# A change to a kernel

A Trainium2 kernel in Tile for eight cores. Each change is traced through the code before it is run; then its result is given, and at the end why.

## The inputs

From the reference program:

~~~python
kernel_name = 'mk_adj_resnorm_d2_adj_256_227f5c'
def setup_float32(seed: int = 0):
    np.random.seed(seed)
    _w = jnp.asarray
    def _rec_inputs():
        import jax
        import jax.numpy as jnp
        _gk = jax.random.key(0)
        x = -0.0003929 + 0.9999 * jax.random.normal(jax.random.fold_in(_gk, 1), (8, 2048, 256), jnp.float32)
        _w = (1.0 + jnp.arange(2048, dtype=jnp.float32)) ** -0.5
        _w = _w / _w.mean()
        _pij = jnp.clip(0.00195312 * _w[:, None] * _w[None, :], 0.0, 1.0)
        _a = jax.random.uniform(jax.random.fold_in(_gk, 2), (2048, 2048)) < _pij
        _a = jnp.logical_or(_a, jnp.swapaxes(_a, -1, -2))
        _a = jnp.logical_or(_a, jnp.eye(2048, dtype=bool))
        _af = _a.astype(jnp.float32)
        _af = _af * jax.random.uniform(jax.random.fold_in(_gk, 3), (2048, 2048), jnp.float32, 0.05, 1)
        adj = _af
        return x, adj
    x, adj = _rec_inputs()
    def _L0_gnn_setup():
        import jax, jax.numpy as jnp
        import numpy as np
        EPS = 1e-05
        def _batchnorm(x, gamma, beta):
            mu = jnp.mean(x, axis=0)
            var = jnp.var(x, axis=0)
            return (x - mu) * jax.lax.rsqrt(var + EPS) * gamma + beta
        key = jax.random.key(0)
        ks = jax.random.split(key, 4)
        b, n, d, h, o = (32, 2048, 256, 512, 256)
        features = jax.random.normal(ks[0], (b, n, d), dtype=jnp.float32)
        A = jax.random.uniform(ks[1], (n, n), dtype=jnp.float32)
        lim1 = float(np.sqrt(6.0 / (d + h)))
        W1 = jax.random.uniform(ks[2], (h, d), minval=-lim1, maxval=lim1, dtype=jnp.float32)
        b1 = jnp.zeros((h,), jnp.float32)
        lim2 = float(np.sqrt(6.0 / (h + o)))
        W2 = jax.random.uniform(ks[3], (o, h), minval=-lim2, maxval=lim2, dtype=jnp.float32)
        b2 = jnp.zeros((o,), jnp.float32)
        g1 = jnp.ones((h,), jnp.float32)
        be1 = jnp.zeros((h,), jnp.float32)
        g2 = jnp.ones((o,), jnp.float32)
        be2 = jnp.zeros((o,), jnp.float32)
        return {'features': features, 'A': A, 'W1': W1, 'b1': b1, 'g1': g1, 'be1': be1, 'W2': W2, 'b2': b2, 'g2': g2, 'be2': be2}
    _L0_gnn_all = _L0_gnn_setup()
    _L0_gnn_in = {k: v for k, v in _L0_gnn_all.items() if k in ('W1', 'b1', 'g1', 'be1', 'W2', 'b2', 'g2', 'be2', )}
    del _L0_gnn_all
    def _L1_gnn_setup():
        import jax, jax.numpy as jnp
        import numpy as np
        B, N, IN_DIM, OUT_DIM, H = (2, 4096, 256, 256, 4)
        HEAD_DIM = OUT_DIM // H
        EDGE_P = 0.01
        key = jax.random.key(0)
        k1, k2, k3 = jax.random.split(key, 3)
        h = jax.random.normal(k1, (B, N, IN_DIM), dtype=jnp.float32)
        W = jax.random.normal(k2, (IN_DIM, 3 * OUT_DIM), dtype=jnp.float32) / np.sqrt(IN_DIM)
        adj = (jax.random.uniform(k3, (N, N)) < EDGE_P).astype(jnp.float32)
        adj = jnp.maximum(adj, jnp.eye(N, dtype=jnp.float32))
        return {'h': h, 'W': W, 'adj': adj}
    _L1_gnn_all = _L1_gnn_setup()
    _L1_gnn_in = {k: v for k, v in _L1_gnn_all.items() if k in ('W', )}
    del _L1_gnn_all
    return {
        "x": x,
        "adj": adj,
        "L0_gnn_W1": _L0_gnn_in["W1"],
        "L0_gnn_b1": _L0_gnn_in["b1"],
        "L0_gnn_g1": _L0_gnn_in["g1"],
        "L0_gnn_be1": _L0_gnn_in["be1"],
        "L0_gnn_W2": _L0_gnn_in["W2"],
        "L0_gnn_b2": _L0_gnn_in["b2"],
        "L0_gnn_g2": _L0_gnn_in["g2"],
        "L0_gnn_be2": _L0_gnn_in["be2"],
        "L1_gnn_W": _L1_gnn_in["W"],
    }
def setup_inputs():
    return {k: jnp.asarray(v).astype(jnp.bfloat16) for k, v in setup_float32(0).items()}
~~~

## The kernel

This version passes the check below.

~~~python
import concourse.bass as bass
from concourse import mybir
FP = mybir.dt.float32
BF = mybir.dt.bfloat16
AF = mybir.ActivationFunctionType
ALU = mybir.AluOpType
AX = mybir.AxisListType
GROUPS = [list(range(8))]
EPS = 1e-5
N = 2048
D = 256
NT = 16
def input_shard_spec():
    return {}
def bc(ap, axis, shape):
    return ap.unsqueeze(axis).to_broadcast(shape)
def after(tc, inst, other, why):
    tc.add_manual_dep(inst.ins, other.ins.name,
                      mybir.DependencyInfo(mybir.DependencyClass.Sync, mybir.DependencyReason.DATA), reason=why)
def kernel(tc, ins, outs):
    nc = tc.nc
    V, S, G, T, SY = nc.vector, nc.scalar, nc.gpsimd, nc.tensor, nc.sync
    x, adj, out = ins["x"], ins["adj"], outs[0]
    W1, W2, W = ins["L0_gnn_W1"], ins["L0_gnn_W2"], ins["L1_gnn_W"]
    cpool = tc.alloc_tile_pool(name="const", bufs=1)
    early = tc.alloc_tile_pool(name="early", bufs=1)
    S.preload_act_table_set("natural_log_exp_and_others")
    pid = SY.partition_id()
    vpid = V.partition_id()
    sh = [early.tile([128, N], BF, name=f"sh{s}") for s in range(2)]
    adjv = adj.rearrange("(p r s) m -> p r s m", r=8, s=2)
    for s in range(2):
        SY.dma_start(out=sh[s][:], in_=adjv[:, bass.ds(pid, 1), s, :].rearrange("p r m -> p (r m)"))
    xb, xlds = [], []
    for b in range(8):
        t = early.tile([128, NT, D], BF, name=f"x{b}")
        xlds.append(SY.dma_start(out=t[:], in_=x[b].rearrange("(p t) d -> p t d", t=NT)))
        xb.append(t)
        if b == 1:
            xown = cpool.tile([128, 8, 2, D], BF, name="xown")
            xv = x.rearrange("b (p r s) d -> p b r (s d)", r=8, s=2)
            lown = SY.dma_start(out=xown[:].rearrange("p b s d -> p b (s d)"),
                                in_=xv[:, :, bass.ds(pid, 1), :].rearrange("p b r f -> p b (r f)"))
            xlds.append(lown)
    for i in range(2, len(xlds)):
        after(tc, xlds[i], xlds[i - 2], "few loads in flight")
    idf = cpool.tile([128, 128], FP, name="idf")
    G.memset(idf[:], 1.0)
    G.affine_select(out=idf[:], in_=idf[:], compare_op=ALU.is_equal, fill=0.0, base=0,
                    pattern=[[-1, 128]], channel_multiplier=1)
    ones = cpool.tile([128, 128], BF, name="ones")
    V.memset(ones[:], 1.0)
    idb = cpool.tile([128, 128], BF, name="idb")
    V.tensor_copy(out=idb[:], in_=idf[:])
    epsc = cpool.tile([128, 1], FP, name="epsc")
    V.memset(epsc[:], EPS)
    onec = cpool.tile([128, 1], FP, name="onec")
    V.memset(onec[:], 1.0)
    sel = {}
    for k in (16, 8, 4):
        sel[k] = cpool.tile([8 * k, k], FP, name=f"sel{k}")
        V.tensor_reduce(out=sel[k][:], in_=idf[0:8 * k, 0:8 * k].rearrange("p (r k) -> p k r", k=k), axis=AX.X, op=ALU.add)
    w1n = early.tile([128, 4, D], BF, name="w1n")
    G.dma_start(out=w1n[:], in_=W1.rearrange("(b p) d -> p b d", p=128))
    w2n = early.tile([128, 2, 512], BF, name="w2n")
    G.dma_start(out=w2n[:], in_=W2.rearrange("(b p) h -> p b h", p=128))
    wq = cpool.tile([128, 2, 768], BF, name="wq")
    G.dma_start(out=wq[:], in_=W.rearrange("(k p) c -> p k c", p=128))
    gb1 = cpool.tile([128, 2, 4], BF, name="gb1")
    G.dma_start(out=gb1[:, 0, :], in_=ins["L0_gnn_g1"].rearrange("(b p) -> p b", p=128))
    G.dma_start(out=gb1[:, 1, :], in_=ins["L0_gnn_be1"].rearrange("(b p) -> p b", p=128))
    gb2 = cpool.tile([128, 2, 2], BF, name="gb2")
    G.dma_start(out=gb2[:, 0, :], in_=ins["L0_gnn_g2"].rearrange("(b p) -> p b", p=128))
    G.dma_start(out=gb2[:, 1, :], in_=ins["L0_gnn_be2"].rearrange("(b p) -> p b", p=128))
    mask = cpool.tile([128, NT, 256], BF, name="mask")
    ATs = early.tile([128, NT, 256], BF, name="ATs")
    w1t = early.tile([128, 2, 512], BF, name="w1t")
    w2t = early.tile([128, 4, D], BF, name="w2t")
    st1 = cpool.tile([128, 4, 4, 6], FP, name="st1")
    st2 = cpool.tile([128, 2, 4, 6], FP, name="st2")
    ps1 = tc.alloc_tile_pool(name="ps1", bufs=1, space=bass.MemoryType.PSUM)
    def gather_sum(pl, k, name):
        pt = ps1.tile([k, 128], FP, name=f"{name}_pt", tag="misc", bufs=2)
        T.transpose(pt[:], pl, idf[:])
        mine = cpool.tile([k, 128], FP, name=f"{name}_mine")
        V.tensor_copy(out=mine[:], in_=pt[:])
        every = cpool.tile([8 * k, 128], FP, name=f"{name}_every")
        with tc.collective(replica_groups=GROUPS, shared_outs=[every[:]], sems=1) as cc:
            (recv,) = cc.sems
            inc = cc.remote_dma_broadcast_einops(every[:], mine[:], remote_sem=recv, repeat="R p f -> S (R p) f")
            trig = cc.last_trigger
            cc.wait_inc(recv, inc, acquire=[every[:]])
        tot = ps1.tile([128, k], FP, name=f"{name}_tot", tag="misc", bufs=2)
        T.matmul(tot[:], lhsT=every[:], rhs=sel[k][:], start=True, stop=True)
        return tot, trig
    shv = [sh[s][:].rearrange("q (p t) -> q t p", t=NT) for s in range(2)]
    rs = cpool.tile([128, 2], FP, name="rs")
    S.activation(ATs[:, 0:8, :].rearrange("p a b -> p (a b)"), sh[0][:], AF.Copy, accum_out=rs[:, 0:1])
    V.tensor_reduce(out=rs[:, 1:2], in_=sh[1][:], axis=AX.X, op=ALU.add)
    dg = cpool.tile([128, 2, 128], FP, name="dg")
    for s in range(2):
        V.tensor_tensor(out=dg[:, s, :],
                        in0=sh[s][:].rearrange("q (p r u) -> q u r p", r=8, u=2)[:, s, bass.ds(vpid, 1), :].rearrange("q r p -> q (r p)"),
                        in1=idf[:], op=ALU.mult)
    dsum = cpool.tile([128, 2], FP, name="dsum")
    V.tensor_reduce(out=dsum[:], in_=dg[:], axis=AX.X, op=ALU.add)
    V.tensor_tensor(out=rs[:], in0=rs[:], in1=dsum[:], op=ALU.subtract)
    cs = ps1.tile([128, 16], FP, name="cs", tag="misc", bufs=2)
    for t in range(NT):
        for s in range(2):
            T.matmul(cs[:, t:t + 1], lhsT=shv[s][:, t, :], rhs=ones[:, 0:1], start=(s == 0), stop=(s == 1))
    pl0 = cpool.tile([128, 16], FP, name="pl0")
    V.tensor_copy(out=pl0[:], in_=cs[:])
    V.tensor_tensor(out=pl0[:, bass.ds(vpid * 2, 2)], in0=pl0[:, bass.ds(vpid * 2, 2)], in1=rs[:], op=ALU.add)
    deg, trig = gather_sum(pl0[:], 16, "deg")
    for ld in xlds[2:4]:
        after(tc, ld, trig, "the exchange goes ahead of the bulk loads")
    dinv = cpool.tile([128, 16], FP, name="dinv")
    S.activation(dinv[:], deg[:], AF.Ln, bias=onec[:])
    S.activation(dinv[:], dinv[:], AF.Exp, scale=-0.5)
    for q in range(4):
        p = ps1.tile([128, 4, 256], BF, name="trp", tag="tr", bufs=2)
        for i in range(4):
            for s in range(2):
                T.transpose(p[:, i, s * 128:(s + 1) * 128], shv[s][:, 4 * q + i, :], idb[:])
        (V.tensor_copy if q % 2 == 0 else S.copy)(out=mask[:, 4 * q:4 * q + 4, :], in_=p[:])
    for b in range(4):
        p = ps1.tile([128, 2, 128], BF, name="wtp", tag="tr", bufs=2)
        for k in range(2):
            T.transpose(p[:, k, :], w1n[:, b, k * 128:(k + 1) * 128], idb[:])
        S.copy(out=w1t[:, :, b * 128:(b + 1) * 128], in_=p[:])
    for b in range(2):
        p = ps1.tile([128, 4, 128], BF, name="wtp2", tag="tr", bufs=2)
        for k in range(4):
            T.transpose(p[:, k, :], w2n[:, b, k * 128:(k + 1) * 128], idb[:])
        S.copy(out=w2t[:, :, b * 128:(b + 1) * 128], in_=p[:])
    for t in range(NT):
        V.tensor_scalar(out=ATs[:, t, :], in0=mask[:, t, :], scalar1=dinv[:, t:t + 1], scalar2=None, op0=ALU.mult)
    down = cpool.tile([128, 2], FP, name="down")
    V.tensor_copy(out=down[:], in_=dinv[:, bass.ds(vpid * 2, 2)])
    dgi = cpool.tile([128, 2, 128], BF, name="dgi")
    for s in range(2):
        V.tensor_scalar(out=dgi[:, s, :], in0=idb[:], scalar1=down[:, s:s + 1], scalar2=None, op0=ALU.mult)
    dbp = ps1.tile([128, 256], FP, name="dbp", tag="misc", bufs=2)
    T.matmul(dbp[:], lhsT=ones[:], rhs=dgi[:].rearrange("p a b -> p (a b)"), start=True, stop=True)
    dbc = cpool.tile([128, 256], FP, name="dbc")
    V.tensor_copy(out=dbc[:], in_=dbp[:])
    h, oT = [], []
    for c in range(4):
        agg = early.tile([128, 2, 2, 256], BF, name="agg", tag="agg", bufs=2)
        for bb in range(2):
            b = 2 * c + bb
            p = ps1.tile([128, 2, 256], FP, name="aggp", tag="agg", bufs=2)
            for d in range(2):
                for t in range(NT):
                    T.matmul(p[:, d, :], lhsT=xb[b][:, t, d * 128:(d + 1) * 128], rhs=ATs[:, t, :], start=(t == 0), stop=False)
                for s in range(2):
                    T.matmul(p[:, d, s * 128:(s + 1) * 128], lhsT=xown[:, b, s, d * 128:(d + 1) * 128], rhs=dgi[:, s, :],
                             start=False, stop=(s == 1))
            V.tensor_tensor(out=agg[:, :, bb, :], in0=p[:], in1=bc(dbc[:], 1, [128, 2, 256]), op=ALU.mult)
        h.append(early.tile([128, 4, 512], BF, name=f"h{c}"))
        for hb in range(4):
            p = ps1.tile([128, 512], FP, name="hp", tag="h", bufs=2)
            for k in range(2):
                T.matmul(p[:], lhsT=w1t[:, k, hb * 128:(hb + 1) * 128], rhs=agg[:, k, :, :].rearrange("p a b -> p (a b)"),
                         start=(k == 0), stop=(k == 1))
            S.copy(out=h[c][:, hb, :], in_=p[:])
            V.bn_stats(out=st1[:, hb, c, :], in_=p[:])
    V.tensor_scalar(out=mask[:], in0=mask[:], scalar1=0.0, scalar2=None, op0=ALU.not_equal)
    def bn_coeffs(st, nb, gb, name):
        mv = cpool.tile([128, nb, 2], FP, name=f"{name}_mv")
        for b in range(nb):
            V.bn_aggr(out=mv[:, b, :], in_=st[:, b, :, :])
        pl = cpool.tile([128, 2, nb], FP, name=f"{name}_pl")
        V.tensor_copy(out=pl[:, 0, :], in_=mv[:, :, 0])
        V.tensor_tensor(out=pl[:, 1, :], in0=mv[:, :, 0], in1=mv[:, :, 0], op=ALU.mult)
        V.tensor_tensor(out=pl[:, 1, :], in0=pl[:, 1, :], in1=mv[:, :, 1], op=ALU.add)
        tot, _ = gather_sum(pl[:].rearrange("p a b -> p (a b)"), 2 * nb, name)
        m = cpool.tile([128, 2, nb], FP, name=f"{name}_m")
        V.tensor_scalar(out=m[:].rearrange("p a b -> p (a b)"), in0=tot[:], scalar1=0.125, scalar2=None, op0=ALU.mult)
        var = cpool.tile([128, nb], FP, name=f"{name}_var")
        V.tensor_tensor(out=var[:], in0=m[:, 0, :], in1=m[:, 0, :], op=ALU.mult)
        V.tensor_tensor(out=var[:], in0=m[:, 1, :], in1=var[:], op=ALU.subtract)
        sc = cpool.tile([128, nb], FP, name=f"{name}_sc")
        S.activation(sc[:], var[:], AF.Ln, bias=epsc[:])
        S.activation(sc[:], sc[:], AF.Exp, scale=-0.5)
        V.tensor_tensor(out=sc[:], in0=sc[:], in1=gb[:, 0, :], op=ALU.mult)
        sf = cpool.tile([128, nb], FP, name=f"{name}_sf")
        V.tensor_tensor(out=sf[:], in0=m[:, 0, :], in1=sc[:], op=ALU.mult)
        V.tensor_tensor(out=sf[:], in0=gb[:, 1, :], in1=sf[:], op=ALU.subtract)
        return sc, sf
    sc1, sf1 = bn_coeffs(st1, 4, gb1, "bn1")
    for c in range(4):
        for b in range(4):
            if b % 2 == 0:
                S.activation(h[c][:, b, :], h[c][:, b, :], AF.Relu, bias=sf1[:, b:b + 1], scale=sc1[:, b:b + 1])
            else:
                V.tensor_scalar(out=h[c][:, b, :], in0=h[c][:, b, :], scalar1=sc1[:, b:b + 1], scalar2=sf1[:, b:b + 1],
                                op0=ALU.mult, op1=ALU.add)
                V.tensor_scalar(out=h[c][:, b, :], in0=h[c][:, b, :], scalar1=0.0, scalar2=None, op0=ALU.max)
        oT.append(cpool.tile([128, 2, 512], BF, name=f"oT{c}"))
        for o in range(2):
            p = ps1.tile([128, 512], FP, name="op", tag="h", bufs=2)
            for k in range(4):
                T.matmul(p[:], lhsT=w2t[:, k, o * 128:(o + 1) * 128], rhs=h[c][:, k, :], start=(k == 0), stop=(k == 3))
            S.copy(out=oT[c][:, o, :], in_=p[:])
            V.bn_stats(out=st2[:, o, c, :], in_=p[:])
    sc2, sf2 = bn_coeffs(st2, 2, gb2, "bn2")
    ds = cpool.tile([128, 2, 128], BF, name="ds")
    dt_ = cpool.tile([128, 2, 128], BF, name="dt")
    for o in range(2):
        V.tensor_scalar(out=ds[:, o, :], in0=idb[:], scalar1=sc2[:, o:o + 1], scalar2=None, op0=ALU.mult)
        V.tensor_scalar(out=dt_[:, o, :], in0=idb[:], scalar1=sf2[:, o:o + 1], scalar2=None, op0=ALU.mult)
    qt, kvs = [], []
    for g in range(8):
        q = cpool.tile([128, 4, 256], BF, name=f"q{g}")
        G.memset(q[:], 0.0)
        qt.append(q)
        kv = cpool.tile([128, 1032], BF, name=f"kvs{g}")
        G.memset(kv[:, 512:1032], 1.0)
        kvs.append(kv)
    ps1.release()
    early.release()
    x1 = xown
    late = tc.alloc_tile_pool(name="late", bufs=1, reuse_waits="tile")
    work = tc.alloc_tile_pool(name="work", bufs=2)
    psr = tc.alloc_tile_pool(name="psr", bufs=8, space=bass.MemoryType.PSUM)
    def stats(z, n, nm):
        st = work.tile([128, n, 6], FP, name=f"{nm}st")
        mv = work.tile([128, n, 2], FP, name=f"{nm}mv")
        for i in range(n):
            V.bn_stats(out=st[:, i, :], in_=z[:, i, :])
            V.bn_aggr(out=mv[:, i, :], in_=st[:, i, :])
        return mv
    def rstd(mv, n, nm):
        r = work.tile([128, n], FP, name=f"{nm}r")
        S.activation(r[:], mv[:, :, 1], AF.Ln, bias=epsc[:])
        S.activation(r[:], r[:], AF.Exp, scale=-0.5)
        return r
    def normalise(E, z, mv, r, dst, n):
        for i in range(n):
            E.tensor_scalar(out=dst[:, i, :], in0=z[:, i, :], scalar1=mv[:, i, 0:1], scalar2=r[:, i:i + 1],
                            op0=ALU.subtract, op1=ALU.mult)
    KVR = 5
    def exchange(g, pieces):
        every = late.tile([128, 8, 1032], BF, name="kvr", tag="kvr", bufs=KVR)
        with tc.collective(replica_groups=GROUPS, shared_outs=[every[:]], sems=len(pieces)) as cc:
            incs = [cc.remote_dma_broadcast_einops(every[:, :, a:b], kvs[g][:, a:b], remote_sem=sem, repeat="R p f -> S p R f")
                    for sem, (a, b) in zip(cc.sems, pieces)]
            for sem, inc, (a, b) in zip(cc.sems, incs, pieces):
                cc.wait_inc(sem, inc, acquire=[every[:, :, a:b]])
        return every
    kvr = {}
    half = cpool.tile([128, 2], FP, name="half")
    V.memset(half[:], -0.5)
    def produce(g, pool, copy):
        z = pool.tile([128, 2, 256], FP, name="z", tag="p")
        T.matmul(z[:], lhsT=idb[:], rhs=xown[:, g, :, :], start=True, stop=False)
        yield
        T.matmul(z[:], lhsT=ones[:], rhs=bc(dt_[:].rearrange("p a b -> p (a b)"), 1, [128, 2, 256]), start=False, stop=False)
        yield
        for i in range(2):
            col = (g % 2) * 256 + i * 128
            for o in range(2):
                T.matmul(z[:, i, o * 128:(o + 1) * 128], lhsT=oT[g // 2][:, o, col:col + 128], rhs=ds[:, o, :],
                         start=False, stop=(i == 1 and o == 1))
        mv = stats(z, 2, "ln1")
        normalise(V, z, mv, rstd(mv, 2, "ln1"), x1[:, g, :, :], 2)
        for _ in range(5):
            yield
        tp = pool.tile([128, 2, 256], BF, name="tp", tag="p")
        for i in range(2):
            for k in range(2):
                T.transpose(tp[:, k, i * 128:(i + 1) * 128], x1[:, g, i, k * 128:(k + 1) * 128], idb[:])
        xt = work.tile([128, 2, 256], BF, name="xt")
        V.tensor_copy(out=xt[:], in_=tp[:])
        for _ in range(3):
            yield
        kk = pool.tile([128, 2, 256], FP, name="kk", tag="p")
        for a in range(2):
            for k in range(2):
                T.matmul(kk[:, a, :], lhsT=wq[:, k, 256 + a * 128:256 + (a + 1) * 128], rhs=xt[:, k, :],
                         start=(k == 0), stop=(k == 1))
            if a == 0:
                yield
        S.copy(out=kvs[g][:, 0:512], in_=kk[:].rearrange("p a n -> p (a n)"))
        yield
        vp = pool.tile([128, 2, 256], FP, name="vp", tag="p")
        for i in range(2):
            for k in range(2):
                T.matmul(vp[:, i, :], lhsT=xt[:, k, i * 128:(i + 1) * 128], rhs=wq[:, k, 512:768], start=(k == 0), stop=(k == 1))
            if i == 0:
                yield
        V.tensor_copy(out=kvs[g][:, 512:1032].rearrange("p (i h d) -> p i h d", i=2, h=4)[:, :, :, 0:64],
                      in_=vp[:].rearrange("p i (h d) -> p i h d", h=4))
        if g < KVR:
            kvr[g] = exchange(g, [(0, 512), (512, 1032)] if g == 0 else [(0, 1032)])
        yield
        qp = pool.tile([128, 2, 256], FP, name="qp", tag="p")
        for a in range(2):
            for k in range(2):
                T.matmul(qp[:, a, :], lhsT=wq[:, k, a * 128:(a + 1) * 128], rhs=xt[:, k, :], start=(k == 0), stop=(k == 1))
            if a == 0:
                yield
        qv = qt[g][:].rearrange("p (a b) n -> p a b n", b=2)
        for b in range(2):
            copy(out=qv[64 * b:64 * b + 64, :, b, :], in_=qp[64 * b:64 * b + 64, :, :])
    LEAD = 3
    with tc.manual_schedule(engines={mybir.EngineType.PE, mybir.EngineType.Pool}):
        pieces = [produce(g, psr, S.copy) for g in range(8)]
        for g in range(8 + LEAD):
            if g < 8:
                for _ in range(3):
                    next(pieces[g])
            if g >= LEAD:
                for _ in pieces[g - LEAD]:
                    pass
    psr.release()
    pss = tc.alloc_tile_pool(name="pss", bufs=3, space=bass.MemoryType.PSUM, reuse_waits="tile")
    psa = tc.alloc_tile_pool(name="psa", bufs=1, space=bass.MemoryType.PSUM, reuse_waits="tile")
    accs, pms = {}, {}
    rc = cpool.tile([128, 8, 2, 4], FP, name="rc")
    WHOLE, HALVES = [0, 1], ([0], [1])
    def scores(g, ii, n, shift=None):
        js, c0, w = ([n], 0, 256) if len(ii) == 2 else ([2 * n, 2 * n + 1], ii[0] * 128, 128)
        s = pss.tile([128, 4, len(js), w], FP, name="s", tag="s")
        for hh in range(4):
            for x_, j in enumerate(js):
                k0 = (hh // 2) * 256 + (j % 2) * 128
                T.matmul(s[:, hh, x_, :], lhsT=kvr[g][:, j // 2, k0:k0 + 128], rhs=qt[g][:, hh, c0:c0 + w], start=True,
                         stop=(shift is None))
                if shift is not None:
                    T.matmul(s[:, hh, x_, :], lhsT=idb[0:4, hh:hh + 1].to_broadcast([4, 128]), rhs=shift[:, c0:c0 + w],
                             start=False, stop=True)
        e = work.tile([128, 4, len(js), w], BF, name="e", tag="e", bufs=3)
        S.activation(e[:], s[:], AF.Exp, scale=0.125)
        pm = work.tile([128, 4, len(js), w], BF, name="pm", tag="pm", bufs=5)
        V.tensor_tensor(out=pm[:], in0=e[:], in1=bc(mask[:, js[0]:js[-1] + 1, c0:c0 + w], 1, [128, 4, len(js), w]), op=ALU.mult)
        pms[g, ii[0], n] = js, pm
    def values(g, ii, n):
        js, pm = pms.pop((g, ii[0], n))
        if n == 0:
            accs[g, ii[0]] = [psa.tile([128, 4, 65], FP, name="acc", tag=f"acc{i}") for i in ii]
        for x_, j in enumerate(js):
            for i in ii:
                c0 = 0 if len(ii) == 1 else i * 128
                for hh in range(4):
                    v0 = 512 + (j % 2) * 260 + hh * 65
                    T.matmul(accs[g, ii[0]][i - ii[0]][:, hh, :], lhsT=pm[:, hh, x_, c0:c0 + 128],
                             rhs=kvr[g][:, j // 2, v0:v0 + 65], start=(j == 0 and hh == 0), stop=(j == NT - 1),
                             skip_group_check=True)
    outv = out.rearrange("b (p r s) d -> b p r (s d)", r=8, s=2)
    def finish(g, ii, quick, flags):
        n, i0 = len(ii), ii[0]
        z = work.tile([128, n, 256], FP, name="z2", tag="z2", bufs=3)
        for i, a in enumerate(accs.pop((g, i0))):
            V.reciprocal(out=rc[:, g, i0 + i, :], in_=a[:, :, 64])
            V.tensor_tensor(out=z[:, i, :].rearrange("p (h d) -> p h d", h=4), in0=a[:, :, 0:64],
                            in1=bc(rc[:, g, i0 + i, :], 2, [128, 4, 64]), op=ALU.mult)
        V.tensor_tensor(out=z[:], in0=z[:], in1=x1[:, g, i0:i0 + n, :], op=ALU.add)
        w = n * 256 + 2 * flags
        y = work.tile([128, w], BF, name="y", tag="y")
        mv = stats(z, n, "ln2")
        yv = y[:, 0:n * 256].rearrange("p (s d) -> p s d", s=n)
        if quick:
            normalise(V, z, mv, rstd(mv, n, "ln2"), yv, n)
        else:
            r = work.tile([128, n], FP, name="ln2p")
            G.tensor_scalar(out=r[:], in0=mv[:, :, 1], scalar1=EPS, scalar2=None, op0=ALU.add)
            G.tensor_tensor(out=r[:], in0=r[:], in1=half[:, 0:n], op=ALU.pow)
            normalise(G, z, mv, r, yv, n)
        if flags:
            safe(y[:, n * 256:w])
        every = late.tile([128, 8, w], BF, name="yr", tag="yr", bufs=2)
        with tc.collective(replica_groups=GROUPS, shared_outs=[every[:]], sems=1) as cc:
            (recv,) = cc.sems
            inc = cc.remote_dma_broadcast_einops(every[:], y[:], remote_sem=recv, repeat="R p f -> S p R f")
            cc.wait_inc(recv, inc, acquire=[every[:]])
        SY.dma_start(out=outv[g][:, :, i0 * 256:(i0 + n) * 256], in_=every[:, :, 0:n * 256])
        return every
    def safe(dst):
        lo = work.tile([128, 64], FP, name="lo")
        flat = rc[:].rearrange("p g i h -> p (g i h)")
        V.tensor_scalar(out=lo[:], in0=flat, scalar1=1e-30, scalar2=None, op0=ALU.is_ge)
        hi = work.tile([128, 64], FP, name="hi")
        V.tensor_scalar(out=hi[:], in0=flat, scalar1=1e20, scalar2=None, op0=ALU.is_le)
        V.tensor_tensor(out=lo[:], in0=lo[:], in1=hi[:], op=ALU.mult)
        V.tensor_reduce(out=dst[:, 0:1], in_=lo[:], axis=AX.X, op=ALU.min)
        V.tensor_copy(out=dst[:, 1:2], in_=dst[:, 0:1])
    steps = [(g, WHOLE, n) for g in range(7) for n in range(NT)] + [(7, ii, n) for ii in HALVES for n in range(8)]
    waiting = []
    def drain(lag):
        last = None
        while len(waiting) > lag:
            g, ii, n = waiting.pop(0)
            values(g, ii, n)
            if n == (15 if len(ii) == 2 else 7):
                last = finish(g, ii, g == 7, g == 7 and ii == [1])
                if g + KVR < 8:
                    kvr[g + KVR] = exchange(g + KVR, [(0, 1032)])
        return last
    with tc.manual_schedule(engines={mybir.EngineType.PE, mybir.EngineType.Pool}):
        for g, ii, n in steps:
            scores(g, ii, n)
            waiting.append((g, ii, n))
            drain({2: 3, 3: 4, 4: 3}.get(n, 2))
        last = drain(0)
    flag = work.tile([128, 1], BF, name="flag")
    V.tensor_reduce(out=flag[:], in_=last[:, :, 256], axis=AX.X, op=ALU.min)
    cnt = psa.tile([1, 1], FP, name="cnt", tag="acc0")
    T.matmul(cnt[:], lhsT=flag[:], rhs=ones[:, 0:1], start=True, stop=True)
    unsafe = work.tile([1, 1], mybir.dt.int32, name="unsafe")
    V.tensor_scalar(out=unsafe[:], in0=cnt[:], scalar1=127.5, scalar2=None, op0=ALU.is_lt)
    redo = nc.values_load(unsafe[0:1, 0:1], min_val=0, max_val=1)
    with tc.If(redo > 0):
        fb = tc.alloc_tile_pool(name="fb", bufs=1)
        for g in range(8):
            kvr[g] = exchange(g, [(0, 1032)])
            shift = fb.tile([4, 2, 128], BF, name="shift", tag="shift", bufs=1)
            for i in range(2):
                pen = fb.tile([128, 8, 256], BF, name="pen", tag="pen", bufs=1)
                for j in range(NT):
                    p = pss.tile([128, 128], BF, name="pent", tag="s")
                    T.transpose(p[:], mask[:, j, i * 128:(i + 1) * 128], idb[:])
                    V.tensor_scalar(out=pen[:, j // 2, (j % 2) * 128:(j % 2) * 128 + 128], in0=p[:], scalar1=1.0, scalar2=3e38,
                                    op0=ALU.subtract, op1=ALU.mult)
                m = fb.tile([128, 4, 8], FP, name="m", tag="m", bufs=2)
                for r in range(8):
                    s = pss.tile([128, 4, 256], FP, name="sm", tag="s")
                    for hh in range(4):
                        k0 = (hh // 2) * 256
                        T.matmul(s[:, hh, :], lhsT=qt[g][:, hh, i * 128:(i + 1) * 128], rhs=kvr[g][:, r, k0:k0 + 256],
                                 start=True, stop=True)
                    for a in range(2):
                        sm = fb.tile([128, 2, 256], FP, name="smm", tag="smm", bufs=1)
                        V.tensor_tensor(out=sm[:], in0=s[:, 2 * a:2 * a + 2, :], in1=bc(pen[:, r, :], 1, [128, 2, 256]), op=ALU.add)
                        V.tensor_reduce(out=m[:, 2 * a:2 * a + 2, r], in_=sm[:], axis=AX.X, op=ALU.max)
                mx = fb.tile([128, 4], FP, name="mx", tag="mx", bufs=2)
                V.tensor_reduce(out=mx[:], in_=m[:], axis=AX.X, op=ALU.max)
                p = pss.tile([4, 128], FP, name="mt", tag="s")
                T.transpose(p[:], mx[:], idf[:])
                V.tensor_scalar(out=shift[:, i, :], in0=p[:], scalar1=-1.0, scalar2=None, op0=ALU.mult)
            for j in range(NT):
                scores(g, WHOLE, j, shift[:].rearrange("h i n -> h (i n)"))
                values(g, WHOLE, j)
            finish(g, WHOLE, True, False)
        fb.release()
    for p in (psa, pss, work, late, cpool):
        p.release()
~~~

## The check

Each version is built for the chip and then run in the instruction-level simulator with its race detector on. The run must end, and the outputs must be finite and agree with the reference within bounds. A version can fail by a data race, a semaphore race, a deadlock, NaN or inf, wrong values, a read of memory that it has not written, or a refusal by the build. The simulator fills memory that was never written with NaN and refuses most reads of bytes that still belong to an earlier tile. Tile gives a tile its slot at its first write; tiles of one tag take their slots in the order in which the code first writes them, while other ready work may be reordered; a deadlock over slots is found when the kernel is built. The race detector takes semaphore waits and drains, with what follows from them, as order. Queue order serves between TensorE's matmuls and transposes, except in the row-tile case below; on another engine it does not order a compute instruction's write after an earlier compute instruction's read, whatever the distance. It also counts as data races, when nothing orders them, two engines on one PSUM bank and 32-partition quadrant, reads included; two matmuls from different row tiles of one tiling mode into one bank and quadrant; and two Pool instructions in which different Q7 cores both read or both write the same 16 partitions, the cores being counted from each operand's start partition. A wait on an engine's compute instruction covers its earlier compute instructions. Most reads of SBUF or PSUM bytes last written under another tensor's name are refused, padding included.

## Change 1, to the kernel above

~~~diff
--- before.py
+++ after.py
@@ -49,16 +49,11 @@
     G.affine_select(out=idf[:], in_=idf[:], compare_op=ALU.is_equal, fill=0.0, base=0,
                     pattern=[[-1, 128]], channel_multiplier=1)
     ones = cpool.tile([128, 128], BF, name="ones")
-    V.memset(ones[:], 1.0)
+    epsc = cpool.tile([128, 1], FP, name="epsc")
+    onec = cpool.tile([128, 1], FP, name="onec")
     idb = cpool.tile([128, 128], BF, name="idb")
-    V.tensor_copy(out=idb[:], in_=idf[:])
-    epsc = cpool.tile([128, 1], FP, name="epsc")
-    V.memset(epsc[:], EPS)
-    onec = cpool.tile([128, 1], FP, name="onec")
-    V.memset(onec[:], 1.0)
-    sel = {}
-    for k in (16, 8, 4):
-        sel[k] = cpool.tile([8 * k, k], FP, name=f"sel{k}")
+    sel = {k: cpool.tile([8 * k, k], FP, name=f"sel{k}") for k in (16, 8, 4)}
+    def select(k):
         V.tensor_reduce(out=sel[k][:], in_=idf[0:8 * k, 0:8 * k].rearrange("p (r k) -> p k r", k=k), axis=AX.X, op=ALU.add)
     w1n = early.tile([128, 4, D], BF, name="w1n")
     G.dma_start(out=w1n[:], in_=W1.rearrange("(b p) d -> p b d", p=128))
@@ -94,43 +89,57 @@
         T.matmul(tot[:], lhsT=every[:], rhs=sel[k][:], start=True, stop=True)
         return tot, trig
     shv = [sh[s][:].rearrange("q (p t) -> q t p", t=NT) for s in range(2)]
+    rr = cpool.tile([128, 2, 2], FP, name="rr")
+    dg = cpool.tile([128, 2, 128], FP, name="dg")
+    dsum = cpool.tile([128, 2], FP, name="dsum")
     rs = cpool.tile([128, 2], FP, name="rs")
-    S.activation(ATs[:, 0:8, :].rearrange("p a b -> p (a b)"), sh[0][:], AF.Copy, accum_out=rs[:, 0:1])
-    V.tensor_reduce(out=rs[:, 1:2], in_=sh[1][:], axis=AX.X, op=ALU.add)
-    dg = cpool.tile([128, 2, 128], FP, name="dg")
-    for s in range(2):
+    pl0 = cpool.tile([128, 16], FP, name="pl0")
+    cs = ps1.tile([128, 2, 16], FP, name="cs", tag="misc", bufs=2)
+    def diag(s):
         V.tensor_tensor(out=dg[:, s, :],
                         in0=sh[s][:].rearrange("q (p r u) -> q u r p", r=8, u=2)[:, s, bass.ds(vpid, 1), :].rearrange("q r p -> q (r p)"),
                         in1=idf[:], op=ALU.mult)
-    dsum = cpool.tile([128, 2], FP, name="dsum")
-    V.tensor_reduce(out=dsum[:], in_=dg[:], axis=AX.X, op=ALU.add)
-    V.tensor_tensor(out=rs[:], in0=rs[:], in1=dsum[:], op=ALU.subtract)
-    cs = ps1.tile([128, 16], FP, name="cs", tag="misc", bufs=2)
-    for t in range(NT):
+    with tc.manual_schedule(engines={mybir.EngineType.DVE}):
+        V.memset(ones[:], 1.0)
+        V.memset(epsc[:], EPS)
+        V.memset(onec[:], 1.0)
+        V.memset(rr[:], 0.0)
         for s in range(2):
-            T.matmul(cs[:, t:t + 1], lhsT=shv[s][:, t, :], rhs=ones[:, 0:1], start=(s == 0), stop=(s == 1))
-    pl0 = cpool.tile([128, 16], FP, name="pl0")
-    V.tensor_copy(out=pl0[:], in_=cs[:])
-    V.tensor_tensor(out=pl0[:, bass.ds(vpid * 2, 2)], in0=pl0[:, bass.ds(vpid * 2, 2)], in1=rs[:], op=ALU.add)
-    deg, trig = gather_sum(pl0[:], 16, "deg")
-    for ld in xlds[2:4]:
+            for t in range(NT):
+                T.matmul(cs[:, s, t:t + 1], lhsT=shv[s][:, t, :], rhs=ones[:, 0:1], start=True, stop=True)
+        S.activation(ATs[:, 0:8, :].rearrange("p a b -> p (a b)"), sh[0][:], AF.Copy, accum_out=rr[:, 0, 0:1])
+        S.activation(ATs[:, 0:4, :].rearrange("p a b -> p (a b)"), sh[1][:, 1024:2048], AF.Copy, accum_out=rr[:, 1, 0:1])
+        V.tensor_copy(out=idb[:], in_=idf[:])
+        select(16)
+        diag(0)
+        V.tensor_reduce(out=rr[:, 1, 1:2], in_=sh[1][:, 0:1024], axis=AX.X, op=ALU.add)
+        diag(1)
+        V.tensor_reduce(out=dsum[:], in_=dg[:], axis=AX.X, op=ALU.add)
+        V.tensor_reduce(out=pl0[:], in_=cs[:].rearrange("p s t -> p t s"), axis=AX.X, op=ALU.add)
+        V.tensor_reduce(out=rs[:], in_=rr[:], axis=AX.X, op=ALU.add)
+        V.tensor_tensor(out=rs[:], in0=rs[:], in1=dsum[:], op=ALU.subtract)
+        V.tensor_tensor(out=pl0[:, bass.ds(vpid * 2, 2)], in0=pl0[:, bass.ds(vpid * 2, 2)], in1=rs[:], op=ALU.add)
+        deg, trig = gather_sum(pl0[:], 16, "deg")
+    select(8)
+    select(4)
+    for ld in xlds[1:3]:
         after(tc, ld, trig, "the exchange goes ahead of the bulk loads")
     dinv = cpool.tile([128, 16], FP, name="dinv")
     S.activation(dinv[:], deg[:], AF.Ln, bias=onec[:])
     S.activation(dinv[:], dinv[:], AF.Exp, scale=-0.5)
     for q in range(4):
-        p = ps1.tile([128, 4, 256], BF, name="trp", tag="tr", bufs=2)
+        p = ps1.tile([128, 4, 256], BF, name="trp", tag="w", bufs=3)
         for i in range(4):
             for s in range(2):
                 T.transpose(p[:, i, s * 128:(s + 1) * 128], shv[s][:, 4 * q + i, :], idb[:])
         (V.tensor_copy if q % 2 == 0 else S.copy)(out=mask[:, 4 * q:4 * q + 4, :], in_=p[:])
     for b in range(4):
-        p = ps1.tile([128, 2, 128], BF, name="wtp", tag="tr", bufs=2)
+        p = ps1.tile([128, 2, 128], BF, name="wtp", tag="w", bufs=3)
         for k in range(2):
             T.transpose(p[:, k, :], w1n[:, b, k * 128:(k + 1) * 128], idb[:])
         S.copy(out=w1t[:, :, b * 128:(b + 1) * 128], in_=p[:])
     for b in range(2):
-        p = ps1.tile([128, 4, 128], BF, name="wtp2", tag="tr", bufs=2)
+        p = ps1.tile([128, 4, 128], BF, name="wtp2", tag="w", bufs=3)
         for k in range(4):
             T.transpose(p[:, k, :], w2n[:, b, k * 128:(k + 1) * 128], idb[:])
         S.copy(out=w2t[:, :, b * 128:(b + 1) * 128], in_=p[:])
@@ -150,7 +159,7 @@
         agg = early.tile([128, 2, 2, 256], BF, name="agg", tag="agg", bufs=2)
         for bb in range(2):
             b = 2 * c + bb
-            p = ps1.tile([128, 2, 256], FP, name="aggp", tag="agg", bufs=2)
+            p = ps1.tile([128, 2, 256], FP, name="aggp", tag="z", bufs=3)
             for d in range(2):
                 for t in range(NT):
                     T.matmul(p[:, d, :], lhsT=xb[b][:, t, d * 128:(d + 1) * 128], rhs=ATs[:, t, :], start=(t == 0), stop=False)
@@ -160,7 +169,7 @@
             V.tensor_tensor(out=agg[:, :, bb, :], in0=p[:], in1=bc(dbc[:], 1, [128, 2, 256]), op=ALU.mult)
         h.append(early.tile([128, 4, 512], BF, name=f"h{c}"))
         for hb in range(4):
-            p = ps1.tile([128, 512], FP, name="hp", tag="h", bufs=2)
+            p = ps1.tile([128, 512], FP, name="hp", tag="w", bufs=3)
             for k in range(2):
                 T.matmul(p[:], lhsT=w1t[:, k, hb * 128:(hb + 1) * 128], rhs=agg[:, k, :, :].rearrange("p a b -> p (a b)"),
                          start=(k == 0), stop=(k == 1))
@@ -200,11 +209,18 @@
                 V.tensor_scalar(out=h[c][:, b, :], in0=h[c][:, b, :], scalar1=0.0, scalar2=None, op0=ALU.max)
         oT.append(cpool.tile([128, 2, 512], BF, name=f"oT{c}"))
         for o in range(2):
-            p = ps1.tile([128, 512], FP, name="op", tag="h", bufs=2)
+            p = ps1.tile([128, 512], FP, name="op", tag="w", bufs=3)
             for k in range(4):
                 T.matmul(p[:], lhsT=w2t[:, k, o * 128:(o + 1) * 128], rhs=h[c][:, k, :], start=(k == 0), stop=(k == 3))
             S.copy(out=oT[c][:, o, :], in_=p[:])
             V.bn_stats(out=st2[:, o, c, :], in_=p[:])
+    LEAD = 3
+    zs = {}
+    def skip(g):
+        zs[g] = ps1.tile([128, 2, 256], FP, name="z", tag="z", bufs=3)
+        T.matmul(zs[g][:], lhsT=idb[:], rhs=xown[:, g, :, :], start=True, stop=False)
+    for g in range(LEAD):
+        skip(g)
     sc2, sf2 = bn_coeffs(st2, 2, gb2, "bn2")
     ds = cpool.tile([128, 2, 128], BF, name="ds")
     dt_ = cpool.tile([128, 2, 128], BF, name="dt")
@@ -219,12 +235,10 @@
         kv = cpool.tile([128, 1032], BF, name=f"kvs{g}")
         G.memset(kv[:, 512:1032], 1.0)
         kvs.append(kv)
-    ps1.release()
     early.release()
     x1 = xown
     late = tc.alloc_tile_pool(name="late", bufs=1, reuse_waits="tile")
     work = tc.alloc_tile_pool(name="work", bufs=2)
-    psr = tc.alloc_tile_pool(name="psr", bufs=8, space=bass.MemoryType.PSUM)
     def stats(z, n, nm):
         st = work.tile([128, n, 6], FP, name=f"{nm}st")
         mv = work.tile([128, n, 2], FP, name=f"{nm}mv")
@@ -253,12 +267,9 @@
     kvr = {}
     half = cpool.tile([128, 2], FP, name="half")
     V.memset(half[:], -0.5)
-    def produce(g, pool, copy):
-        z = pool.tile([128, 2, 256], FP, name="z", tag="p")
-        T.matmul(z[:], lhsT=idb[:], rhs=xown[:, g, :, :], start=True, stop=False)
-        yield
+    def rows(g):
+        z = zs[g]
         T.matmul(z[:], lhsT=ones[:], rhs=bc(dt_[:].rearrange("p a b -> p (a b)"), 1, [128, 2, 256]), start=False, stop=False)
-        yield
         for i in range(2):
             col = (g % 2) * 256 + i * 128
             for o in range(2):
@@ -266,56 +277,53 @@
                          start=False, stop=(i == 1 and o == 1))
         mv = stats(z, 2, "ln1")
         normalise(V, z, mv, rstd(mv, 2, "ln1"), x1[:, g, :, :], 2)
-        for _ in range(5):
-            yield
-        tp = pool.tile([128, 2, 256], BF, name="tp", tag="p")
+    xts = {}
+    def turn(g):
+        tp = ps1.tile([128, 2, 256], BF, name="tp", tag="w", bufs=3)
         for i in range(2):
             for k in range(2):
                 T.transpose(tp[:, k, i * 128:(i + 1) * 128], x1[:, g, i, k * 128:(k + 1) * 128], idb[:])
-        xt = work.tile([128, 2, 256], BF, name="xt")
-        V.tensor_copy(out=xt[:], in_=tp[:])
-        for _ in range(3):
-            yield
-        kk = pool.tile([128, 2, 256], FP, name="kk", tag="p")
+        xts[g] = work.tile([128, 2, 256], BF, name="xt")
+        V.tensor_copy(out=xts[g][:], in_=tp[:])
+    def keys(g):
+        xt = xts[g]
+        kk = ps1.tile([128, 2, 256], FP, name="kk", tag="w", bufs=3)
         for a in range(2):
             for k in range(2):
                 T.matmul(kk[:, a, :], lhsT=wq[:, k, 256 + a * 128:256 + (a + 1) * 128], rhs=xt[:, k, :],
                          start=(k == 0), stop=(k == 1))
-            if a == 0:
-                yield
         S.copy(out=kvs[g][:, 0:512], in_=kk[:].rearrange("p a n -> p (a n)"))
-        yield
-        vp = pool.tile([128, 2, 256], FP, name="vp", tag="p")
+        vp = ps1.tile([128, 2, 256], FP, name="vp", tag="w", bufs=3)
         for i in range(2):
             for k in range(2):
                 T.matmul(vp[:, i, :], lhsT=xt[:, k, i * 128:(i + 1) * 128], rhs=wq[:, k, 512:768], start=(k == 0), stop=(k == 1))
-            if i == 0:
-                yield
-        V.tensor_copy(out=kvs[g][:, 512:1032].rearrange("p (i h d) -> p i h d", i=2, h=4)[:, :, :, 0:64],
-                      in_=vp[:].rearrange("p i (h d) -> p i h d", h=4))
+        (V.tensor_copy if g % 2 == 0 else S.copy)(
+            out=kvs[g][:, 512:1032].rearrange("p (i h d) -> p i h d", i=2, h=4)[:, :, :, 0:64],
+            in_=vp[:].rearrange("p i (h d) -> p i h d", h=4))
         if g < KVR:
             kvr[g] = exchange(g, [(0, 512), (512, 1032)] if g == 0 else [(0, 1032)])
-        yield
-        qp = pool.tile([128, 2, 256], FP, name="qp", tag="p")
+    def queries(g):
+        xt = xts.pop(g)
+        qp = ps1.tile([128, 2, 256], FP, name="qp", tag="w", bufs=3)
         for a in range(2):
             for k in range(2):
                 T.matmul(qp[:, a, :], lhsT=wq[:, k, a * 128:(a + 1) * 128], rhs=xt[:, k, :], start=(k == 0), stop=(k == 1))
-            if a == 0:
-                yield
         qv = qt[g][:].rearrange("p (a b) n -> p a b n", b=2)
         for b in range(2):
-            copy(out=qv[64 * b:64 * b + 64, :, b, :], in_=qp[64 * b:64 * b + 64, :, :])
-    LEAD = 3
+            S.copy(out=qv[64 * b:64 * b + 64, :, b, :], in_=qp[64 * b:64 * b + 64, :, :])
     with tc.manual_schedule(engines={mybir.EngineType.PE, mybir.EngineType.Pool}):
-        pieces = [produce(g, psr, S.copy) for g in range(8)]
-        for g in range(8 + LEAD):
-            if g < 8:
-                for _ in range(3):
-                    next(pieces[g])
-            if g >= LEAD:
-                for _ in pieces[g - LEAD]:
-                    pass
-    psr.release()
+        for g in range(LEAD):
+            rows(g)
+        turn(0)
+        for g in range(8):
+            if g < 7:
+                turn(g + 1)
+            keys(g)
+            if g + LEAD < 8:
+                skip(g + LEAD)
+                rows(g + LEAD)
+            queries(g)
+    ps1.release()
     pss = tc.alloc_tile_pool(name="pss", bufs=3, space=bass.MemoryType.PSUM, reuse_waits="tile")
     psa = tc.alloc_tile_pool(name="psa", bufs=1, space=bass.MemoryType.PSUM, reuse_waits="tile")
     accs, pms = {}, {}
@@ -334,7 +342,7 @@
                              start=False, stop=True)
         e = work.tile([128, 4, len(js), w], BF, name="e", tag="e", bufs=3)
         S.activation(e[:], s[:], AF.Exp, scale=0.125)
-        pm = work.tile([128, 4, len(js), w], BF, name="pm", tag="pm", bufs=5)
+        pm = work.tile([128, 4, len(js), w], BF, name="pm", tag="pm", bufs=6)
         V.tensor_tensor(out=pm[:], in0=e[:], in1=bc(mask[:, js[0]:js[-1] + 1, c0:c0 + w], 1, [128, 4, len(js), w]), op=ALU.mult)
         pms[g, ii[0], n] = js, pm
     def values(g, ii, n):
@@ -399,11 +407,15 @@
                 if g + KVR < 8:
                     kvr[g + KVR] = exchange(g + KVR, [(0, 1032)])
         return last
+    def lag(ii, n):
+        if len(ii) == 1:
+            return (3, 3, 3, 4, 5, 4, 3, 2)[n]
+        return 3 if n < 3 or n > 11 else 4 if n == 3 or n > 8 else 5
     with tc.manual_schedule(engines={mybir.EngineType.PE, mybir.EngineType.Pool}):
         for g, ii, n in steps:
             scores(g, ii, n)
             waiting.append((g, ii, n))
-            drain({2: 3, 3: 4, 4: 3}.get(n, 2))
+            drain(lag(ii, n))
         last = drain(0)
     flag = work.tile([128, 1], BF, name="flag")
     V.tensor_reduce(out=flag[:], in_=last[:, :, 256], axis=AX.X, op=ALU.min)
~~~

### Trace

1. Hunks in order.
   - a: `ones`, `epsc`, `onec`, `idb` lose their writers here. `sel` becomes a dict of tiles, and `select(k)` fills one.
   - b: the degree part moves into a DVE `manual_schedule`. `rr` is new, `cs` becomes [128,2,16], the row sums split differently, and trig gates `xlds[1:3]`.
   - c: tags `tr`, `h` become `w` (3), and `agg` in PSUM becomes `z` (3).
   - d: `skip(0..2)` opens three z groups before bn2.
   - e: `ps1` outlives `early`; `psr` and the generator are replaced by `rows`, `turn`, `keys`, `queries`. The odd-g V copy moves to ScalarE.
   - f: `pm` bufs go from 5 to 6, with a new lag table.

2. Constants. Who writes `ones`, `epsc`, `onec`, `idb` now? The block has `V.memset(ones[:], 1.0)`, the two other memsets and `V.tensor_copy(out=idb[:], in_=idf[:])`. All precede their first readers in code: `cs` reads `ones`, dinv's Ln reads `onec`, and the mask transposes read `idb`. `select(16)` comes before `gather_sum(...,16,...)`; `select(8)` and `select(4)` come before bn1 (2*4=8) and bn2 (2*2=4). Every selector is written before its matmul.

3. Row sums. `rr` is zeroed whole. ScalarE then puts the sum of sh0's 2048 columns in `rr[:,0,0]` and the sum of sh1's columns 1024..2047 in `rr[:,1,0]`. DVE puts sh1's 0..1023 in `rr[:,1,1]`, and `rr[:,0,1]` stays 0. Reducing X on [128,2,2] gives [128,2], both totals complete. The second activation's scratch is `ATs[:,0:4,:]`, 4*256=1024, matching its input. The two scratch writes and the later real `ATs` write touch a named tile, so they are tracked. Output dtypes are FP32, so no narrow accumulation occurs.

4. Column sums. 32 matmuls write distinct columns of `cs` with `start=True, stop=True`. Does each start destroy earlier columns? The Trainium skill's PSUM page says a first matmul clears bits over the bank, not data, and none of these columns accumulates later. `cs[:].rearrange("p s t -> p t s")` reduced over s gives [128,16] from a single PSUM input, and every element was written. The values equal the old ones up to rounding.

5. DVE order in the block. Trips: memsets; idb (waits Pool's idf); select; diag(0) (sh0); reduce sh1; diag(1); dsum; pl0 (waits PE, which needs `ones`, issued first); rr reduce (waits ScalarE, which needs rr's memset, issued earlier); then pl0's update and `mine`. Can an earlier entry wait on a later one? Each producer on PE or ScalarE depends only on memsets and loads ahead of it. The `misc` slots go cs 0, deg_pt 1, deg_tot 0, and cs is freed by the pl0 reduce before that. No cycle.

6. Load gates. The list is x0, x1, lown, x2, ... so `xlds[1:3]` is x1 and lown. Does the exchange need either? It needs sh0/sh1, idf and pl0; sh loads are issued before x0 on SY. So a held x1 on SY does not withhold anything that trig waits for. x2 waits on x1 through the i-2 chain, again after trig. Acyclic.

7. PSUM banks: misc 2 + w 3 + z 3 = 8. The largest `w` tile is 512 FP32 or [128,4,256] BF, 2 KiB, one bank. `z` is 2 KiB. Exactly full and legal. After `ps1`, s is 4 KiB × 3 = 6 banks plus two accs = 8, as the earlier layout.

8. Held z groups. `skip(0..2)` each start a whole bank, and bn2's transposes and tot go to `misc`. Could another start clear a z bank's bits before `rows`? z slots are separate banks, and no other z tile is written before rows. Then `dt_` and ds matmuls come with start=False onto set bits: sum kept. aggp tiles 0..7 finish earlier by `agg`'s read. `rows(g)` normalises into `x1[:, g]`, which is xown; skip(g) read only that g, and earlier, so the overwrite is tracked.

9. Slots in the manual PE block, by hand. rows 0,1,2; tp0, tp1, kk0 take w slots in turn; vp0 needs tp0's copy, qp0 needs tp1's copy. skip(3) needs z0 released by normalise(0), whose rows(0) is already issued. At g=1 tp2 needs kk0's copy and xt2 takes xt0's slot; xt0's last reader is queries(0), already issued at g=0. Middle g=4: skip(7) needs z4 read, and rows(4) was issued at g=1. Last g=7: no turn, no skip. Every wanted slot is freed by work earlier in code order, so that order itself satisfies all waits. The work statistics tags (2) are also freed by prior normalises.

10. Odd-g `S.copy` of vp: PSUM to SBUF bf16, out [128,2,4,64] inside 520 = 2*4*65 columns. Column 64 of each head keeps the memset 1.0. ScalarE may read PSUM. The exchange is emitted after the write. Legal.

11. Pool release order. `early.release()` now runs with `ps1`, allocated after it, still open; `ps1.release()` then runs after `late` and `work` opened. Would the build insist on one last-in-first-out stack? early, late and work are SBUF, ps1 is PSUM; within each space the order is still last in, first out. Whether a single order over spaces is enforced is not shown, and the Trainium skill does not say. This remains a residual doubt, not a finding.

12. Lags. Whole g: 3,3,3,4,5,5,5,5,5,4,4,4,3,3,3,3. At n=0..2 values(g-1,13..15) run, with finish at n=2. values(g,0) first runs at n=5, after finish, so acc slots are freed by issued work. Live pm at scores is at most 5 waiting + 1 = 6, equal to bufs. At n=9, six waiting fall to 4: two drained. In the halves, first half: n=4 leaves 5, n=5 has 6 and drains 2, n=7 leaves 6 and 7. Second half: n=1 drains 6, n=2 drains 7 and finishes half 0. acc1 was freed at finish(6). `drain(lag)`'s parameter shadows the function only inside drain.

13. kvr reuse: exchange(g+5) follows values(g,15), and scores(g) are all older; scores of g+1 use another slot. No reader of the old slot is issued later.

14. SBUF, per partition, padded to 32 B: cpool 70,112; late 82,560 + 16,384 = 98,944; work about 30,400 with pm at 12,288; fb 6,976. Sum about 206,432 against about 212,800, so about 6,400 spare. The early phase adds 110,592 to cpool and is smaller. Fits.

15. Weighing. The riskiest new accesses are the z groups held open across bn2, closed by the separate `tag="z"` banks, and six live pm tiles, closed by `bufs=6`. The release order across spaces is the one unproved point. No definite fault was found, so the forecast is that the version passes.

Verdict before the run: it passes the check (chance of passing: 84 in 100).

### Result

The version passed the check.

## Why change 1 passed

A near version read memory that it had not written, or went out of bounds:

~~~text
concourse.bass_interp.WorkerFailure: Worker process crashed during simulation: 1 (exit code 1), 2 (exit code 1), 3 (exit code 1), 4 (exit code 1), 5 (exit code 1), 6 (exit code 1), 7 (exit code 1), 8 (exit code 1)
Worker 1 raised RuntimeError: Attempt to read data for sbuf tensor ones_130 (id: 18) accessed memory that's uninitialized
(The other workers' errors are in this exception's `raised`, and on stderr.)
~~~

From that version to this one:

~~~diff
--- before.py
+++ after.py
@@ -96,7 +96,4 @@
     pl0 = cpool.tile([128, 16], FP, name="pl0")
     cs = ps1.tile([128, 2, 16], FP, name="cs", tag="misc", bufs=2)
-    for s in range(2):
-        for t in range(NT):
-            T.matmul(cs[:, s, t:t + 1], lhsT=shv[s][:, t, :], rhs=ones[:, 0:1], start=True, stop=True)
     def diag(s):
         V.tensor_tensor(out=dg[:, s, :],
@@ -108,4 +105,7 @@
         V.memset(onec[:], 1.0)
         V.memset(rr[:], 0.0)
+        for s in range(2):
+            for t in range(NT):
+                T.matmul(cs[:, s, t:t + 1], lhsT=shv[s][:, t, :], rhs=ones[:, 0:1], start=True, stop=True)
         S.activation(ATs[:, 0:8, :].rearrange("p a b -> p (a b)"), sh[0][:], AF.Copy, accum_out=rr[:, 0, 0:1])
         S.activation(ATs[:, 0:4, :].rearrange("p a b -> p (a b)"), sh[1][:, 1024:2048], AF.Copy, accum_out=rr[:, 1, 0:1])
~~~

The easiest place to break was the input of the column sums. Change 1 takes `V.memset(ones[:], 1.0)` away from the tile's allocation and puts it inside the DVE `manual_schedule`. The kernel stays right because the 32 `T.matmul(cs[:, s, t:t + 1], ..., rhs=ones[:, 0:1], ...)` lines now stand after that memset, in the same block.

The near version differs only there. Its `cs` loop stands right after `cs = ps1.tile(...)`, before the block. Its message is "Attempt to read data for sbuf tensor ones_130 ... accessed memory that's uninitialized". Tile draws a read-after-write edge from an access to earlier writers in the code. A matmul written above the memset therefore has no writer to wait for, and the later memset can at most be ordered behind that read. The message names the tensor but not the instruction; the reader is likely the first `cs` matmul, since `ones` has no earlier reader in that version.

The deciding rule comes from the code's order as Tile traces it, and the simulator message confirms it. In the kernel before change 1 the memset followed the allocation of `ones` directly, well above the `cs` loop. The other moved constants also keep writer before reader: `onec` before dinv's `Ln`, `idb` before the mask transposes.

On a chip. No chip run of this version is shown, and a pass in the simulator leaves that open.

The trace in hindsight. The forecast was right. Step 2 decided it: it lists the writer of `ones` and puts it before the `cs` matmuls, exactly the order that the near version breaks.

Step 3 is false in "Output dtypes are FP32": the two activations write `ATs`, which is BF; only their `accum_out` tile `rr` is FP, so its conclusion on accumulation stands. Step 5 says that each producer on PE or ScalarE depends only on memsets and loads; the transpose ahead of `mine` also reads `pl0`, but `pl0`'s update stands earlier in the DVE order, so its conclusion that there is no cycle stands.

Recounts agree: the lag table with six live `pm` tiles, eight PSUM banks, and 206,432 bytes against about 212,800.

Step 11 left open whether `early` and `ps1` must be released in one order across spaces. The build accepted this order, which settles that doubt for this kernel.

To carry over. When a change moves a constant's memset away from its allocation, list every reader and check that each one stands after the memset in code order, because Tile gives a read no wait on a write that is traced later.
